# A change to a kernel

A Trainium2 kernel in raw Bass. Each change is traced through the code before it is run; then its result is given, and at the end why.

## The kernel

This version passes the check below. Lines that stand in the diff are not repeated here, as marked.

~~~python
from contextlib import ExitStack
import numpy as np
import concourse.bass as bass
from concourse import mybir
P = 128
QUAD = 32
TILES = 2
CHUNK = 4
GROUP = 4
# ... lines 10 to 24 stand in the diff
        if runs and v == runs[-1][0] + runs[-1][1]:
            runs[-1][1] += 1
        else:
            runs.append([v, 1, n])
    return runs
def dlrm_tower(nc, table, dense, ids, ids_t, W1, b1, W2, b2, W3, out):
    fp32, fp32r, int32 = mybir.dt.float32, mybir.dt.float32r, mybir.dt.int32
    ALU, ACT = mybir.AluOpType, mybir.ActivationFunctionType
    B, F = ids.shape
    D = dense.shape[1]
    N1, N2 = W2.shape
    V = F + 1
    KT = -(-F // 4)
    last_rows = (F - 4 * (KT - 1)) * QUAD
    NS = P * TILES
    PAIRS = B // NS
    UNITS = P // (GROUP * GROUPS_PER_UNIT)
# ... lines 42 to 48 stand in the diff
    TR = table[ON_CHIP[0]].shape[0]
    M = ROWS_AT_MOST // P
    TP = TR // M
    assert all(table[f].shape[0] == TR for f in ON_CHIP) and TP * M == TR
# ... lines 53 to 95 stand in the diff
        table_landed = [sem(f"table_landed{s}") for s in range(2)]
# ... lines 97 to 105 stand in the diff
        pads_zeroed = sem("pads_zeroed")
        onehot_ready = sem("onehot_ready")
        filled = [sem(f"filled{b}") for b in range(2)]
# ... lines 109 to 114 stand in the diff
        h2_ready = sem("h2_ready")
        y_ps_ready = sem("y_ps_ready")
# ... lines 117 to 199 stand in the diff
            pool.wait_ge(ident_zeroed, 1)
            nc.gpsimd.affine_select(out=ident[:], in_=ident[:], compare_op=ALU.not_equal, fill=1.0,
                                    base=0, pattern=[[-1, P]], channel_multiplier=1).then_inc(ident_ready, 1)
            nc.gpsimd.iota(row_id[:], pattern=[[1, M]], base=0, channel_multiplier=M).then_inc(row_id_ready, 1)
            def gather(s):
                for n, f in enumerate(gathered):
                    nc.gpsimd.indirect_dma_start(
                        out=rows[:, s, n, :], out_offset=None, in_=table[f],
# ... lines 208 to 220 stand in the diff
        def _(act):
            def copy(out_ap, in_ap):
                return nc.scalar.activation(out_ap, in_ap, ACT.Copy)
            def relu1(q, p, b):
                act.wait_ge(layer1_ready, (2 * q + p) * 2 + (b + 1))
                for c in (2 * b, 2 * b + 1):
                    last = nc.scalar.activation(h1[:, c, :], mlp_ps[b][:, c % 2, :], ACT.Relu, bias=bias1[:, c:c + 1])
                last.then_inc(h1_ready, 1)
            def relu2(q, p):
                act.wait_ge(layer2_ready, 2 * q + (p + 1))
# ... lines 231 to 252 stand in the diff
                relu1(PAIRS // 2 - 1, 1, b)
            relu2(PAIRS // 2 - 1, 1)
        @block.vector
# ... lines 256 to 308 stand in the diff
                for m in range(M):
                    for part in (table_hi, table_lo):
                        last = nc.tensor.matmul(looked_up[b], part[:, x, m, :], onehot[:, x % 2, m, :],
# ... lines 312 to 334 stand in the diff
                    at = h * P + (u * GROUPS_PER_UNIT + g) * GROUP
                    last = nc.tensor.matmul(gram_ps[:, g, 0:GROUP * F].rearrange("p (s g) -> p s g", s=GROUP),
                                            vecs[:, at:at + GROUP, :].rearrange("d s v -> d (s v)"),
                                            vecs[:, at:at + GROUP, 0:F], start=True, stop=True)
# ... lines 339 to 351 stand in the diff
                if m == 0:
                    pe.wait_ge(h1_ready, (2 * q + p) * 2 + 2)
                for c in range(C1):
                    last = nc.tensor.matmul(mlp_ps[m][:, 0, :], w2[:, c, m * P:(m + 1) * P], h1[:, c, :],
                                            start=(c == 0), stop=(c == C1 - 1))
                if m == C2 - 1:
                    last.then_inc(layer2_ready, 1)
            def layer3(q, p):
                pe.wait_ge(h2_ready, 2 * q + (p + 1))
                for m in range(C2):
# ... lines 362 to 387 stand in the diff
                layer1(PAIRS // 2 - 1, 1, c)
            for m in range(C2):
                layer2(PAIRS // 2 - 1, 1, m)
            layer3(PAIRS // 2 - 1, 1)
def kernel(**inputs):
    import concourse.bacc as bacc
    from concourse.bass_utils import run_bass_kernel_spmd
    nc = bacc.Bacc("TRN2", target_bir_lowering=False, num_devices=1)
    inputs["ids_t"] = np.asarray(inputs["ids"]).T[list(ON_CHIP)]
    arrays, aps = {}, {}
    for name, a in inputs.items():
        a = np.ascontiguousarray(a)
        arrays[f"in_{name}"] = a
        aps[name] = nc.dram_tensor(f"in_{name}", a.shape, mybir.dt.from_np(a.dtype), kind="ExternalInput").ap()
    B, F = inputs["ids"].shape
    out = nc.dram_tensor("out_y", (B, 1), mybir.dt.float32, kind="ExternalOutput").ap()
    dlrm_tower(nc, [aps[f"tbl_{f}"] for f in range(F)], aps["r_dense_features"], aps["ids"], aps["ids_t"],
               aps["W_top1"], aps["b_top1"], aps["W_top2"], aps["b_top2"], aps["W_top3"], out)
    return run_bass_kernel_spmd(nc, [arrays], core_ids=[0]).results[0]["out_y"]
~~~

## The check

Each version is built for the chip and then run in the instruction-level simulator with its race detector on. The run must end, and the outputs must be finite and agree with the reference within bounds. A version can fail by a data race, a semaphore race, a deadlock, NaN or inf, wrong values, a read of memory that it has not written, or a refusal by the build. The simulator fills memory that was never written with NaN and refuses most reads of bytes that still belong to an earlier tile.

## Change 1, to the kernel above

~~~diff
--- before.py
+++ after.py
@@ -10,15 +10,16 @@
 GROUPS_PER_UNIT = 16
 ROWS_AT_MOST = 1024
 SLOTS = 4
-ON_CHIP = (9, 14, 15, 16, 24, 25)
-CHUNK_VECTORS = [[0, 1, 2, 3], [4, 5, 6, 7], [10, 11, 12, 13], [17, 18, 19, 20], [21, 22, 23], [8, 26]]
+ON_CHIP = (14, 15, 16, 24, 25)
+DMA = 16
+CHUNK_VECTORS = [[0, 1, 2, 3], [4, 5, 6, 7], [8, 9, 10, 11], [17, 18, 19, 20], [21, 22, 23], [12, 13, 26]]
 DOT_BLOCKS = {0: (0, 1), 1: (2, 3)}
-STEPS = [("transpose 0", 0), ("transpose 0", 1), ("layer 1", 0), ("look up", 0), ("transpose 0", 2), ("look up", 1),
-         ("layer 1", 1), ("look up", 2), ("transpose 0", 3), ("look up", 3), ("transpose 0", 4), ("layer 1", 2),
-         ("look up", 4), ("transpose 0", 5), ("look up", 5), ("gram", 0), ("layer 1", 3),
+STEPS = [("transpose 0", 0), ("transpose 0", 1), ("look up", 0), ("look up", 1), ("layer 1", 0), ("transpose 0", 2),
+         ("look up", 2), ("layer 1", 1), ("transpose 0", 3), ("look up", 3), ("transpose 0", 4), ("look up", 4),
+         ("transpose 0", 5), ("layer 1", 2), ("gram", 0), ("layer 1", 3),
          ("transpose 1", 0), ("transpose 1", 1), ("gram", 1), ("transpose 1", 2), ("transpose 1", 3), ("layer 2", 0),
          ("transpose 1", 4), ("transpose 1", 5), ("layer 2", 1), ("gram", 2), ("layer 3", 0), ("gram", 3)]
-DMA = 16
+BUILD_AHEAD = {("transpose 1", 4): 0, ("layer 3", 0): 1}
 def runs_of(vectors):
     runs = []
     for n, v in enumerate(vectors):
@@ -42,7 +43,7 @@
     C1, C2 = N1 // P, N2 // P
     first_pair_row = D + F
     last_dense_row = first_pair_row + F * (F - 1) // 2
-    WEIGHT_DMAS = 4 + (F - 1) + 4
+    WEIGHT_DMAS = 6 + (F - 1) + 4
     gathered = [f for f in range(F) if f not in ON_CHIP]
     sources = gathered + [F]
     G, X = len(gathered), len(ON_CHIP)
@@ -53,43 +54,48 @@
     CHUNKS = len(CHUNK_VECTORS)
     assert sorted(sum(CHUNK_VECTORS, [])) == sources
     fills = [step for step in STEPS if step[0] in ("look up", "transpose 0", "transpose 1")]
-    PER_BANK = len(fills) // 2
-    assert len(fills) == X + 2 * CHUNKS == 2 * PER_BANK
-    def fill_no(kind, n):
-        at = fills.index((kind, n))
+    FILLS = len(fills)
+    assert FILLS == X + 2 * CHUNKS
+    def fill_no(p, kind, n):
+        at = p * FILLS + fills.index((kind, n))
         return at % 2, at // 2
+    def last_fill(p, kind, b):
+        return max(fill_no(p, *fill)[1] for fill in fills if fill[0] == kind and fill_no(p, *fill)[0] == b)
     with ExitStack() as ctx:
         def sb(name, shape, dt=fp32):
             return ctx.enter_context(nc.sbuf_tensor(name, shape, dt))
         def sem(name):
             return ctx.enter_context(nc.semaphore(name))
         ids_sb = sb("ids_sb", [P, SLOTS, F], int32)
-        rows = sb("rows", [P, SLOTS, len(sources), D])
+        rows = sb("rows", [P, SLOTS, G, D])
+        dense_rows = sb("dense_rows", [P, TILES, D])
         ids_wide = sb("ids_wide", [TP, X, NS], int32)
         row_id = sb("row_id", [TP, M], int32)
         onehot = sb("onehot", [TP, 2, M, NS], fp32r)
         table_hi = sb("table_hi", [TP, X, M, D], fp32r)
         table_lo = sb("table_lo", [TP, X, M, D], fp32r)
         vecs = sb("vecs", [D, NS, QUAD])
-        dense_t = sb("dense_t", [D, 2, NS])
-        dots = sb("dots", [P, 2, KT, NS])
+        dots = sb("dots", [P, KT + 1, NS])
+        dots_hi = sb("dots_hi", [P, KT + 1, NS], fp32r)
+        dots_lo = sb("dots_lo", [P, KT + 1, NS], fp32r)
         h1 = sb("h1", [P, C1, NS])
         h2 = sb("h2", [P, C2, NS])
-        y = sb("y", [1, B])
-        w_dots = sb("w_dots", [P, KT, N1])
-        w_dense = sb("w_dense", [D, 2, N1])
+        y = sb("y", [QUAD + 1, PAIRS // 2, NS])
+        w1_hi = sb("w1_hi", [P, KT + 1, N1], fp32r)
+        w1_lo = sb("w1_lo", [P, KT + 1, N1], fp32r)
         w2 = sb("w2", [P, C1, N2])
         w3 = sb("w3", [P, C2])
         bias1 = sb("bias1", [P, C1])
         bias2 = sb("bias2", [P, C2])
         ident = sb("ident", [P, P])
-        staging = [dots[0:TP, 1, 0:M * D // NS, :], h1[0:TP, 0:M * D // NS, :]]
+        staging = [dots[0:TP].rearrange("p k s -> p (k s)")[:, s * M * D:(s + 1) * M * D] for s in range(2)]
+        w1 = rows[:, 2:4].rearrange("p s g d -> p (s g d)")[:, 0:(KT + 2) * N1].rearrange("p (k n) -> p k n", n=N1)
         fill_ps = [ctx.enter_context(nc.psum_tensor(f"fill_ps{b}", [P, CHUNK, P], fp32)) for b in range(2)]
         gram_ps = ctx.enter_context(nc.psum_tensor("gram_ps", [P, GROUPS_PER_UNIT, P], fp32))
         mlp_ps = [ctx.enter_context(nc.psum_tensor(f"mlp_ps{b}", [P, 2, NS], fp32)) for b in range(2)]
         looked_up = [fill_ps[b][:].rearrange("d v s -> d (v s)")[:, 0:NS] for b in range(2)]
         ids_landed = [sem(f"ids_landed{s}") for s in range(SLOTS)]
-        dense_landed = [sem(f"dense_landed{s}") for s in range(SLOTS)]
+        dense_landed = [sem(f"dense_landed{h}") for h in range(TILES)]
         rows_landed = [sem(f"rows_landed{s}") for s in range(SLOTS)]
         gathers_begun = sem("gathers_begun")
         ids_wide_landed = sem("ids_wide_landed")
@@ -97,9 +103,10 @@
         table_hi_ready = sem("table_hi_ready")
         table_lo_ready = sem("table_lo_ready")
         weights_landed = sem("weights_landed")
-        w_dots_zeroed = sem("w_dots_zeroed")
-        w_dense_landed = sem("w_dense_landed")
-        w_dense_summed = sem("w_dense_summed")
+        w1_zeroed = sem("w1_zeroed")
+        w1_summed = sem("w1_summed")
+        w1_hi_ready = sem("w1_hi_ready")
+        w1_lo_ready = sem("w1_lo_ready")
         ident_zeroed = sem("ident_zeroed")
         ident_ready = sem("ident_ready")
         row_id_ready = sem("row_id_ready")
@@ -109,6 +116,9 @@
         moved = [sem(f"moved{b}") for b in range(2)]
         gram_ready = sem("gram_ready")
         dots_moved = [sem(f"dots_moved{e}") for e in range(2)]
+        split_hi = sem("split_hi")
+        split_lo = sem("split_lo")
+        dots_padded = sem("dots_padded")
         layer1_ready = sem("layer1_ready")
         h1_ready = sem("h1_ready")
         layer2_ready = sem("layer2_ready")
@@ -117,83 +127,72 @@
         y_moved = sem("y_moved")
         out_written = sem("out_written")
         ids_of = ids.rearrange("(q s p) f -> q s p f", s=SLOTS, p=P)
-        dense_of = dense.rearrange("(q s p) d -> q s p d", s=SLOTS, p=P)
+        dense_of = dense.rearrange("(i h p) d -> i h p d", h=TILES, p=P)
         def run_pairs(engine, pair):
-            pair(0, 0, False)
-            pair(0, 1, True)
-            with engine.Fori(1, PAIRS // 2) as q:
-                for p in range(2):
-                    pair(q, p, True)
+            pair(0, 0, first=True)
+            with engine.Fori(0, PAIRS // 2 - 1) as q:
+                pair(q, 1)
+                pair(q + 1, 0)
+            pair(PAIRS // 2 - 1, 1, last=True)
         def before(q, p):
             return (q, 0) if p else (q - 1, 1)
-        def move_fill(copy, b, kind, n, p):
+        def after(q, p):
+            return (q + 1, 0) if p else (q, 1)
+        def move_fill(copy, b, kind, n):
             if kind == "look up":
                 return copy(vecs[:, :, ON_CHIP[n]], looked_up[b])
             h = int(kind[-1])
             for f, m, at in runs_of(CHUNK_VECTORS[n]):
                 last = copy(vecs[:, h * P:(h + 1) * P, f:f + m].rearrange("d s v -> d v s"), fill_ps[b][:, at:at + m, :])
                 if f + m == V:
-                    last = copy(dense_t[:, p, h * P:(h + 1) * P], fill_ps[b][:, at + m - 1, :])
+                    last = copy(dots[:, KT, h * P:(h + 1) * P], fill_ps[b][:, at + m - 1, :])
             return last
-        def move_dots(copy, blocks, p, h, u):
+        def move_dots(copy, blocks, h, u):
             at = h * P + u * GROUP * GROUPS_PER_UNIT
             for s in blocks:
                 for r in range(4):
                     n = len(range(r, F, 4))
                     last = copy(
-                        dots[r * QUAD:(r + 1) * QUAD, p, 0:n, at + s:at + GROUP * GROUPS_PER_UNIT:GROUP]
+                        dots[r * QUAD:(r + 1) * QUAD, 0:n, at + s:at + GROUP * GROUPS_PER_UNIT:GROUP]
                         .rearrange("f k g -> f g k"),
                         gram_ps[s * QUAD:(s + 1) * QUAD, :, s * F + r:(s + 1) * F:4])
             return last
         block = ctx.enter_context(nc.Block())
         @block.sync
         def _(sp):
-            sp.dma_start(ids_sb[:, 0, :], ids_of[0, 0]).then_inc(ids_landed[0], DMA)
+            for s in range(SLOTS):
+                sp.dma_start(ids_sb[:, s, :], ids_of[0, s]).then_inc(ids_landed[s], DMA)
+                if s < TILES:
+                    sp.dma_start(dense_rows[:, s, :], dense_of[0, s]).then_inc(dense_landed[s], DMA)
+                if s < 2:
+                    sp.dma_start(staging[s], table[ON_CHIP[s]].rearrange("(p m) d -> p (m d)", m=M)).then_inc(table_landed[s], DMA)
             sp.dma_start(ids_wide[:], ids_t[:, 0:NS].partition_broadcast(TP)).then_inc(ids_wide_landed, DMA)
-            for x, f in enumerate(ON_CHIP):
-                if x >= 2:
-                    sp.wait_ge(table_lo_ready, x - 1)
-                sp.dma_start(staging[x % 2].rearrange("p a b -> p (a b)"),
-                             table[f].rearrange("(p m) d -> p (m d)", m=M)).then_inc(table_landed[x % 2], DMA)
-                if x < SLOTS:
-                    if x:
-                        sp.dma_start(ids_sb[:, x, :], ids_of[0, x]).then_inc(ids_landed[x], DMA)
-                    sp.dma_start(rows[:, x, G, :], dense_of[0, x]).then_inc(dense_landed[x], DMA)
-            sp.dma_start(w_dense[:, 0, :], W1[0:D, :]).then_inc(w_dense_landed, DMA)
-            sp.dma_start(w_dense[:, 1, :], W1[last_dense_row:last_dense_row + D, :]).then_inc(w_dense_landed, DMA)
-            sp.dma_start(w2[:], W2.rearrange("(c p) n -> p c n", p=P)).then_inc(weights_landed, DMA)
-            sp.dma_start(w3[:], W3.rearrange("(c p) o -> p (c o)", p=P), allow_slow_non_contiguous=True).then_inc(weights_landed, DMA)
-            sp.dma_start(bias1[:], b1.rearrange("(c p) -> p c", p=P), allow_slow_non_contiguous=True).then_inc(weights_landed, DMA)
-            sp.dma_start(bias2[:], b2.rearrange("(c p) -> p c", p=P), allow_slow_non_contiguous=True).then_inc(weights_landed, DMA)
-            sp.wait_ge(w_dots_zeroed, 1)
-            row = first_pair_row
-            for g in range(F - 1):
-                at, n = (g % 4) * QUAD, F - 1 - g
-                sp.dma_start(w_dots[at + g + 1:at + F, g // 4, :], W1[row:row + n, :]).then_inc(weights_landed, DMA)
-                row += n
-            for r in range(4):
-                at, n = r * QUAD + F, len(range(r, F, 4))
-                sp.dma_start(w_dots[at:at + 1, 0:n, :],
-                             W1[D + r:D + F:4, :].rearrange("(o k) n -> o k n", o=1)).then_inc(weights_landed, DMA)
-            def load_ids_wide(q, p):
-                sp.wait_ge(onehot_ready, (2 * q + p) * X)
-                at = (2 * q + p) * NS
-                source = ids_t[:, at:at + NS] if isinstance(q, int) else ids_t[:, bass.ds(at, NS)]
-                sp.dma_start(ids_wide[:], source.partition_broadcast(TP)).then_inc(ids_wide_landed, DMA)
-            load_ids_wide(0, 1)
+            for x in range(2, X):
+                sp.wait_ge(table_lo_ready, x - 1)
+                sp.dma_start(staging[x % 2], table[ON_CHIP[x]].rearrange("(p m) d -> p (m d)", m=M)).then_inc(table_landed[x % 2], DMA)
+            def load_pair(i, p, q_of_slots):
+                if q_of_slots is not None:
+                    for s in (2 * p, 2 * p + 1):
+                        sp.wait_ge(rows_landed[s], q_of_slots * (G * DMA))
+                        sp.dma_start(ids_sb[:, s, :], ids_of[bass.ds(q_of_slots, 1), s].rearrange("o p f -> (o p) f")).then_inc(ids_landed[s], DMA)
+                sp.wait_ge(onehot_ready, i * X)
+                cols = ids_t[:, i * NS:(i + 1) * NS] if isinstance(i, int) else ids_t[:, bass.ds(i * NS, NS)]
+                sp.dma_start(ids_wide[:], cols.partition_broadcast(TP)).then_inc(ids_wide_landed, DMA)
+                for h in range(TILES):
+                    (q, pp) = (0, 0) if isinstance(i, int) else before(q_of_slots, p)
+                    b, no = fill_no(pp, f"transpose {h}", CHUNKS - 1)
+                    sp.wait_ge(filled[b], q * FILLS + (no + 1))
+                    tile = dense_of[i, h] if isinstance(i, int) else dense_of[bass.ds(i, 1), h].rearrange("o p d -> (o p) d")
+                    sp.dma_start(dense_rows[:, h, :], tile).then_inc(dense_landed[h], DMA)
+            load_pair(1, 1, None)
             with sp.Fori(1, PAIRS // 2) as q:
                 for p in range(2):
-                    for h in range(TILES):
-                        s = 2 * p + h
-                        sp.wait_ge(rows_landed[s], q * (G * DMA))
-                        sp.dma_start(ids_sb[:, s, :], ids_of[bass.ds(q, 1), s].rearrange("o p f -> (o p) f")).then_inc(ids_landed[s], DMA)
-                        b, no = fill_no(f"transpose {h}", CHUNKS - 1)
-                        sp.wait_ge(filled[b], (2 * (q - 1) + p) * PER_BANK + (no + 1))
-                        sp.dma_start(rows[:, s, G, :], dense_of[bass.ds(q, 1), s].rearrange("o p d -> (o p) d")).then_inc(dense_landed[s], DMA)
-                    load_ids_wide(q, p)
+                    load_pair(2 * q + p, p, q)
             sp.wait_ge(y_moved, PAIRS)
-            sp.dma_start(out.rearrange("b o -> o b"), y[:], allow_slow_non_contiguous=True).then_inc(out_written, DMA)
-            sp.wait_ge(out_written, DMA)
+            out_of = out.rearrange("(q p s) o -> p (o q) s", p=2, s=NS)
+            for p in range(2):
+                sp.dma_start(out_of[p:p + 1], y[p * QUAD:p * QUAD + 1]).then_inc(out_written, DMA)
+            sp.wait_ge(out_written, 2 * DMA)
         @block.gpsimd
         def _(pool):
             nc.gpsimd.memset(ident[:], 0.0).then_inc(ident_zeroed, 1)
@@ -208,13 +207,15 @@
                         in_offset=bass.IndirectOffsetOnAxis(ap=ids_sb[:, s, f:f + 1], axis=0),
                     ).then_inc(rows_landed[s], DMA)
             for s in range(SLOTS):
+                if s == 2:
+                    pool.wait_ge(w1_lo_ready, 1)
                 pool.wait_ge(ids_landed[s], DMA)
                 gather(s)
             with pool.Fori(1, PAIRS // 2) as q:
                 for s in range(SLOTS):
                     pool.wait_ge(ids_landed[s], (q + 1) * DMA)
-                    b, no = fill_no(f"transpose {s % 2}", CHUNKS - 1)
-                    pool.wait_ge(filled[b], (2 * (q - 1) + s // 2) * PER_BANK + (no + 1))
+                    b, no = fill_no(s // 2, f"transpose {s % 2}", CHUNKS - 1)
+                    pool.wait_ge(filled[b], (q - 1) * FILLS + (no + 1))
                     pool.sem_inc(gathers_begun, 1)
                     gather(s)
         @block.scalar
@@ -231,22 +232,47 @@
                 for m in range(C2):
                     last = nc.scalar.activation(h2[:, m, :], mlp_ps[m][:, 0, :], ACT.Relu, bias=bias2[:, m:m + 1])
                 last.then_inc(h2_ready, 1)
-            def pair(q, p, mlp):
+            def split(q, p, h):
+                act.wait_ge(dots_moved[0], (2 * q + p) * (TILES * UNITS) + ((h + 1) * UNITS))
+                tile = slice(h * P, (h + 1) * P)
+                copy(dots_hi[:, :, tile], dots[:, :, tile]).then_inc(split_hi, 1)
+            def pair(q, p, first=False, last=False):
                 for kind, n in STEPS:
-                    if (kind, n) in fills and fill_no(kind, n)[0] == 1:
-                        act.wait_ge(filled[1], (2 * q + p) * PER_BANK + (fill_no(kind, n)[1] + 1))
-                        move_fill(copy, 1, kind, n, p).then_inc(moved[1], 1)
+                    if (kind, n) in fills:
+                        b, no = fill_no(p, kind, n)
+                        if b == 1:
+                            act.wait_ge(filled[1], q * FILLS + (no + 1))
+                            move_fill(copy, 1, kind, n).then_inc(moved[1], 1)
                     elif kind == "gram":
                         act.wait_ge(gram_ready, (2 * q + p) * (TILES * UNITS) + (n + 1))
-                        move_dots(copy, DOT_BLOCKS[1], p, n // UNITS, n % UNITS).then_inc(dots_moved[1], 1)
-                    elif kind == "layer 1" and n % 2 and mlp:
+                        move_dots(copy, DOT_BLOCKS[1], n // UNITS, n % UNITS).then_inc(dots_moved[1], 1)
+                        if n % UNITS == UNITS - 1:
+                            split(q, p, n // UNITS)
+                    elif kind == "layer 1" and n % 2 and not first:
                         relu1(*before(q, p), n // 2)
-                    elif (kind, n) == ("layer 2", C2 - 1) and mlp:
+                    elif (kind, n) == ("layer 2", C2 - 1) and not first:
                         relu2(*before(q, p))
+            act.dma_start(w1[:, KT, :], W1[0:D, :]).then_inc(weights_landed, DMA)
+            act.dma_start(w1[:, KT + 1, :], W1[last_dense_row:last_dense_row + D, :]).then_inc(weights_landed, DMA)
+            act.dma_start(w2[:], W2.rearrange("(c p) n -> p c n", p=P)).then_inc(weights_landed, DMA)
+            act.dma_start(w3[:], W3.rearrange("(c p) o -> p (c o)", p=P), allow_slow_non_contiguous=True).then_inc(weights_landed, DMA)
+            act.dma_start(bias1[:], b1.rearrange("(c p) -> p c", p=P), allow_slow_non_contiguous=True).then_inc(weights_landed, DMA)
+            act.dma_start(bias2[:], b2.rearrange("(c p) -> p c", p=P), allow_slow_non_contiguous=True).then_inc(weights_landed, DMA)
+            act.wait_ge(w1_zeroed, 1)
+            row = first_pair_row
+            for g in range(F - 1):
+                at, n = (g % 4) * QUAD, F - 1 - g
+                act.dma_start(w1[at + g + 1:at + F, g // 4, :], W1[row:row + n, :]).then_inc(weights_landed, DMA)
+                row += n
+            for r in range(4):
+                at, n = r * QUAD + F, len(range(r, F, 4))
+                act.dma_start(w1[at:at + 1, 0:n, :],
+                              W1[D + r:D + F:4, :].rearrange("(o k) n -> o k n", o=1)).then_inc(weights_landed, DMA)
             for x in range(X):
                 act.wait_ge(table_landed[x % 2], (x // 2 + 1) * DMA)
-                copy(table_hi[:, x].rearrange("p m d -> p (m d)"),
-                     staging[x % 2].rearrange("p a b -> p (a b)")).then_inc(table_hi_ready, 1)
+                copy(table_hi[:, x].rearrange("p m d -> p (m d)"), staging[x % 2]).then_inc(table_hi_ready, 1)
+            act.wait_ge(w1_summed, 1)
+            copy(w1_hi[:], w1[:, 0:KT + 1, :]).then_inc(w1_hi_ready, 1)
             act.wait_ge(weights_landed, WEIGHT_DMAS * DMA)
             run_pairs(act, pair)
             for b in range(2):
@@ -256,53 +282,67 @@
         def _(dve):
             def build_onehot(q, p, x):
                 if x >= 2:
-                    b, no = fill_no("look up", x - 2)
-                    dve.wait_ge(filled[b], (2 * q + p) * PER_BANK + (no + 1))
+                    b, no = fill_no(p, "look up", x - 2)
+                    dve.wait_ge(filled[b], q * FILLS + (no + 1))
                 nc.vector.tensor_tensor(
                     onehot[:, x % 2], ids_wide[:, x, :].unsqueeze(1).to_broadcast([TP, M, NS]),
                     row_id[:].unsqueeze(2).to_broadcast([TP, M, NS]), ALU.is_equal).then_inc(onehot_ready, 1)
             def move_y(q, p):
                 dve.wait_ge(y_ps_ready, 2 * q + (p + 1))
-                at = (2 * q + p) * NS
-                to = y[:, at:at + NS] if isinstance(q, int) else y[:, bass.ds(at, NS)]
+                to = y[p * QUAD:p * QUAD + 1, q, :] if isinstance(q, int) else \
+                    y[p * QUAD:p * QUAD + 1, bass.ds(q, 1), :].rearrange("o q s -> o (q s)")
                 nc.vector.tensor_scalar(to, mlp_ps[1][0:1, 1, :], 1.0, None, ALU.mult).then_inc(y_moved, 1)
-            def pair(q, p, mlp):
+            def split(q, p, h):
+                dve.wait_ge(split_hi, (2 * q + p) * TILES + (h + 1))
+                tile = slice(h * P, (h + 1) * P)
+                nc.vector.tensor_tensor(dots_lo[:, :, tile], dots[:, :, tile], dots_hi[:, :, tile].bitcast(fp32),
+                                        ALU.subtract).then_inc(split_lo, 1)
+            def pair(q, p, first=False, last=False):
                 for kind, n in STEPS:
-                    if (kind, n) in fills and fill_no(kind, n)[0] == 0:
-                        dve.wait_ge(filled[0], (2 * q + p) * PER_BANK + (fill_no(kind, n)[1] + 1))
-                        move_fill(nc.vector.tensor_copy, 0, kind, n, p).then_inc(moved[0], 1)
+                    if (kind, n) in fills:
+                        b, no = fill_no(p, kind, n)
+                        if b == 0:
+                            dve.wait_ge(filled[0], q * FILLS + (no + 1))
+                            move_fill(nc.vector.tensor_copy, 0, kind, n).then_inc(moved[0], 1)
                     elif kind == "gram":
                         dve.wait_ge(gram_ready, (2 * q + p) * (TILES * UNITS) + (n + 1))
-                        move_dots(nc.vector.tensor_copy, DOT_BLOCKS[0], p, n // UNITS, n % UNITS).then_inc(dots_moved[0], 1)
-                    elif kind == "layer 3" and mlp:
+                        move_dots(nc.vector.tensor_copy, DOT_BLOCKS[0], n // UNITS, n % UNITS).then_inc(dots_moved[0], 1)
+                        if n % UNITS == UNITS - 1:
+                            split(q, p, n // UNITS)
+                    elif kind == "layer 3" and not first:
                         move_y(*before(q, p))
-                    if (kind, n) == fills[0]:
-                        dve.wait_ge(ids_wide_landed, (2 * q + (p + 1)) * DMA)
-                        for x in range(2):
-                            build_onehot(q, p, x)
                     if kind == "look up" and n + 2 < X:
                         build_onehot(q, p, n + 2)
-            nc.vector.memset(w_dots[:], 0.0).then_inc(w_dots_zeroed, 1)
+                    if (kind, n) in BUILD_AHEAD and not last:
+                        if BUILD_AHEAD[kind, n] == 0:
+                            dve.wait_ge(ids_wide_landed, (2 * q + (p + 2)) * DMA)
+                        build_onehot(*after(q, p), BUILD_AHEAD[kind, n])
+            nc.vector.memset(w1[:, 0:KT, :], 0.0).then_inc(w1_zeroed, 1)
             nc.vector.memset(vecs[:, :, V:QUAD], 0.0).then_inc(pads_zeroed, 1)
             for x in range(X):
                 dve.wait_ge(table_hi_ready, x + 1)
-                nc.vector.tensor_tensor(table_lo[:, x].rearrange("p m d -> p (m d)"),
-                                        staging[x % 2].rearrange("p a b -> p (a b)"),
+                nc.vector.tensor_tensor(table_lo[:, x].rearrange("p m d -> p (m d)"), staging[x % 2],
                                         table_hi[:, x].rearrange("p m d -> p (m d)").bitcast(fp32),
                                         ALU.subtract).then_inc(table_lo_ready, 1)
-            dve.wait_ge(w_dense_landed, 2 * DMA)
-            nc.vector.tensor_tensor(w_dense[:, 0, :], w_dense[:, 0, :], w_dense[:, 1, :], ALU.add).then_inc(w_dense_summed, 1)
+            nc.vector.memset(dots[last_rows:P, KT - 1, :], 0.0).then_inc(dots_padded, 1)
+            dve.wait_ge(weights_landed, WEIGHT_DMAS * DMA)
+            nc.vector.tensor_tensor(w1[:, KT, :], w1[:, KT, :], w1[:, KT + 1, :], ALU.add).then_inc(w1_summed, 1)
+            dve.wait_ge(w1_hi_ready, 1)
+            nc.vector.tensor_tensor(w1_lo[:], w1[:, 0:KT + 1, :], w1_hi[:].bitcast(fp32), ALU.subtract).then_inc(w1_lo_ready, 1)
             dve.wait_ge(row_id_ready, 1)
+            dve.wait_ge(ids_wide_landed, DMA)
+            for x in range(2):
+                build_onehot(0, 0, x)
             run_pairs(dve, pair)
             move_y(PAIRS // 2 - 1, 1)
         @block.tensor
         def _(pe):
             def wait_bank(q, p, b, no):
-                if not (isinstance(q, int) and p == 0 and no == 0):
-                    pe.wait_ge(moved[b], (2 * q + p) * PER_BANK + no)
-            def look_up(q, p, x):
-                b, no = fill_no("look up", x)
-                if isinstance(q, int) and p == 0:
+                if not (isinstance(q, int) and q == 0 and no == 0):
+                    pe.wait_ge(moved[b], q * FILLS + no)
+            def look_up(q, p, x, first):
+                b, no = fill_no(p, "look up", x)
+                if first:
                     pe.wait_ge(table_lo_ready, x + 1)
                 pe.wait_ge(onehot_ready, (2 * q + p) * X + (x + 1))
                 wait_bank(q, p, b, no)
@@ -312,23 +352,24 @@
                                                 start=(m == 0 and part is table_hi), stop=(m == M - 1 and part is table_lo))
                 last.then_inc(filled[b], 1)
             def transpose(q, p, h, n):
-                b, no = fill_no(f"transpose {h}", n)
+                b, no = fill_no(p, f"transpose {h}", n)
                 s = 2 * p + h
                 if n == 0:
                     pe.wait_ge(rows_landed[s], (q + 1) * (G * DMA))
-                    pe.wait_ge(dense_landed[s], (q + 1) * DMA)
+                    pe.wait_ge(dense_landed[h], (2 * q + (p + 1)) * DMA)
                 wait_bank(q, p, b, no)
                 for at, v in enumerate(CHUNK_VECTORS[n]):
-                    last = nc.tensor.transpose(fill_ps[b][:, at, :], rows[:, s, sources.index(v), :], ident[:])
+                    source = dense_rows[:, h, :] if v == F else rows[:, s, gathered.index(v), :]
+                    last = nc.tensor.transpose(fill_ps[b][:, at, :], source, ident[:])
                 last.then_inc(filled[b], 1)
-            def gram(q, p, n):
+            def gram(q, p, n, first):
                 h, u = n // UNITS, n % UNITS
                 if u == 0:
                     for b in range(2):
-                        no = max(fill_no(kind, m)[1] for kind, m in STEPS[:STEPS.index(("gram", n))]
-                                 if (kind, m) in fills and fill_no(kind, m)[0] == b)
-                        pe.wait_ge(moved[b], (2 * q + p) * PER_BANK + (no + 1))
-                if not (isinstance(q, int) and p == 0 and n == 0):
+                        pe.wait_ge(moved[b], q * FILLS + (last_fill(p, f"transpose {h}", b) + 1))
+                        if h == 0:
+                            pe.wait_ge(moved[b], q * FILLS + (last_fill(p, "look up", b) + 1))
+                if not (first and n == 0):
                     for e in range(2):
                         pe.wait_ge(dots_moved[e], (2 * q + p) * (TILES * UNITS) + n)
                 for g in range(GROUPS_PER_UNIT):
@@ -339,13 +380,11 @@
                 last.then_inc(gram_ready, 1)
             def layer1(q, p, c):
                 if c == 0:
-                    for e in range(2):
-                        pe.wait_ge(dots_moved[e], (2 * q + (p + 1)) * (TILES * UNITS))
+                    pe.wait_ge(split_lo, (2 * q + (p + 1)) * TILES)
                 to, cols = mlp_ps[c // 2][:, c % 2, :], slice(c * P, (c + 1) * P)
-                nc.tensor.matmul(to, w_dense[:, 0, cols], dense_t[:, p, :], start=True, stop=False)
-                for k in range(KT):
-                    n = last_rows if k == KT - 1 else P
-                    last = nc.tensor.matmul(to, w_dots[0:n, k, cols], dots[0:n, p, k, :], start=False, stop=(k == KT - 1))
+                for k in range(KT + 1):
+                    for turn, (a, b) in enumerate(((w1_hi, dots_hi), (w1_hi, dots_lo), (w1_lo, dots_hi))):
+                        last = nc.tensor.matmul(to, a[:, k, cols], b[:, k, :], start=(k == turn == 0), stop=(k == KT and turn == 2))
                 if c % 2:
                     last.then_inc(layer1_ready, 1)
             def layer2(q, p, m):
@@ -362,26 +401,23 @@
                     last = nc.tensor.matmul(mlp_ps[1][0:1, 1, :], w3[:, m:m + 1], h2[:, m, :],
                                             start=(m == 0), stop=(m == C2 - 1))
                 last.then_inc(y_ps_ready, 1)
-            def pair(q, p, mlp):
-                if mlp and isinstance(q, int):
-                    pe.wait_ge(w_dense_summed, 1)
-                    pe.wait_ge(weights_landed, WEIGHT_DMAS * DMA)
+            def pair(q, p, first=False, last=False):
                 for kind, n in STEPS:
                     if kind == "look up":
-                        look_up(q, p, n)
+                        look_up(q, p, n, first)
                     elif kind in ("transpose 0", "transpose 1"):
                         transpose(q, p, int(kind[-1]), n)
                     elif kind == "gram":
-                        gram(q, p, n)
-                    elif mlp:
-                        if kind == "layer 1":
-                            layer1(*before(q, p), n)
-                        elif kind == "layer 2":
-                            layer2(*before(q, p), n)
-                        elif kind == "layer 3":
-                            layer3(*before(q, p))
+                        gram(q, p, n, first)
+                    elif kind == "layer 1" and not first:
+                        layer1(*before(q, p), n)
+                    elif kind == "layer 2" and not first:
+                        layer2(*before(q, p), n)
+                    elif kind == "layer 3" and not first:
+                        layer3(*before(q, p))
             pe.wait_ge(ident_ready, 1)
             pe.wait_ge(pads_zeroed, 1)
+            pe.wait_ge(dots_padded, 1)
             run_pairs(pe, pair)
             pe.wait_ge(y_moved, PAIRS - 1)
             for c in range(C1):
~~~

### Trace

1. Inventory in diff order.
 - Constants: five `ON_CHIP` tables, new `CHUNK_VECTORS`, new `STEPS`, `BUILD_AHEAD`.
 - Fill numbering: `fill_no(p, kind, n)` over `FILLS`, plus `last_fill`.
 - Buffers: `dense_rows`, single-buffered `dots` with row `KT`, `dots_hi/lo`, `w1_hi/lo`, `y` on partitions 0 and 32; `staging` aliases `dots`, `w1` aliases `rows[:, 2:4]`.
 - Semaphores: `dense_landed` per half; `w1_*`, `split_hi`, `split_lo`, `dots_padded`.
 - Loop rotated by one pair; SP gets `load_pair`; weights move to the ACT queue; gathers of slots 2 and 3 wait.
 - ACT and DVE gain `split`; one-hots are built ahead; layer 1 uses three fp32r products.

2. Shapes. `CHUNK_VECTORS` and `ON_CHIP` give F=26, V=27, G=21, X=5, KT=7, `last_rows`=64. Sorted chunks are 0–13, 17–23, 26, equal to `sources`. The steps hold 5+6+6=17 fills, so that assert holds.

3. Do odd fills break the banks? With 34 fills per q, each bank gets 17. For p=0, `at`=0..16, for p=1, 17..33; the next q restarts at bank 0 with base `q * FILLS`. `wait_bank` asks `moved[b] >= q*17 + no`, the previous move of that bank; only q=0, no=0 skips. For p=1, no is at least 8, so nothing else skips. Consistent on first, middle and last trips.

4. Space. Taking D=128, N1=512, N2=256 (C1=4, C2=2 from the `mlp_ps` indexing) and M=8, bytes per partition: ids_sb 416, rows 43008, dense_rows 1024, ids_wide 5120, row_id 32, onehot 16384, tables 40960, vecs 32768, the three dots 24576, h1 4096, h2 2048, w1_hi/lo 32768, w2 4096, w3, biases and ident about 544: 207840. `y` adds 2·B. The Trainium skill puts the usable space near 208 KiB, so B=2048 fits and leaves about 900. B is not printed, so no refusal follows from this.

5. Aliased `w1`: 9·512=4608 floats against 2·21·128=5376. The memset covers rows 0–6 and the first two DMAs rows 7 and 8; the remaining DMAs follow `act.wait_ge(w1_zeroed, 1)`. Increments are 6+25+4=35, matching `WEIGHT_DMAS`. DVE sums, ACT makes `w1_hi` after `w1_summed`, DVE makes `w1_lo` after `w1_hi_ready`, and the Pool gather into slot 2 has `pool.wait_ge(w1_lo_ready, 1)`. No reader of `w1` remains then.

6. Aliased `staging`: 2·1024 floats fill all 8·256 of `dots`. Does the memset of `dots[64:128, 6, :]` hit a pending read of `staging[1]`? ACT's reads finish under `table_hi_ready` 5; DVE's own x=3 read precedes in queue order, and the x=4 subtract lies between. The Trainium skill describes VectorE as strict FIFO with a pipeline flush after each op, and this is a read followed by a write. Later ACT writes to `dots` follow `w1_summed`, after those reads.

7. Uninitialised `dots`? r=0,1 write 7 columns, r=2,3 write 6; the missing partitions 64–127 of k=6 are the memset. Gram partitions 27–31 come from zeroed `vecs` pads. Row 7 comes from vector 26 in chunk 5, whose runs are (12,2,0) and (26,1,2). All read bytes are written.

8. One-hots and `ids_wide`. Pair 0 makes 5 increments; SP reloads after `onehot_ready >= 5`; build-ahead waits for landing 32. For pair 2, SP waits 10 and DVE needs 48. Onehot slot 0 is rewritten after gram 0's `gram_ready`, after look up 4 in PE order. No cycle appears, and the last pair skips its build.

9. `dense_rows`: load i waits for `filled` of pair i−1's chunk 5 of that half; PE waits `dense_landed[h] >= (2q+p+1)*16`. In the SP program this follows the `ids_wide` load, so DVE's wait at ("transpose 1", 4) can be met. Gathers use `(q-1)*17+no+1` with p=s//2, the slot's own previous transposes.

10. Single-buffered `dots`, across pairs. Layer 1 chunk 0 waits `split_lo` for the previous pair's two halves and precedes chunk 5 and gram 0 on PE. New writes to `dots` therefore follow both splits. `dots_hi` is rewritten after gram 1, which PE runs after layer 1 chunk 3. `move_y` precedes gram 3 on DVE, so `split_lo` also covers `mlp_ps[1]`.

11. Output: DVE writes partition 0 or 32, both quadrant starts. SP waits for `y_moved` of all pairs, then two DMAs total 32. Layer 1 reads `w1_hi/lo` after `split_lo`, which DVE raises after making `w1_lo`.

12. The split inside one pair. ACT runs `move_dots(copy, DOT_BLOCKS[1], ...).then_inc(dots_moved[1], 1)`, eight activations into `dots`, then `split`: `act.wait_ge(dots_moved[0], ...)` and `copy(dots_hi[:, :, tile], dots[:, :, tile])`. What orders ACT's own writes before this read? For pair 0, h=0: n=0's move is covered, because gram 1 on PE waits `dots_moved[1] >= 1` and ACT waits `gram_ready >= 2`. For n=1, ACT writes samples of the second half of the tile, raises `dots_moved[1]` to 2, and waits `dots_moved[0] >= 2`, which DVE raises.

13. Can that DVE wait imply ACT's move finished? DVE's chain to 2 is `gram_ready >= 2` plus its own copies of blocks 0 and 1. No wait on `dots_moved[1]` enters it. If DVE is already done, ACT's read of `dots` issues directly behind ACT's last write of the same bytes.

14. Does the ACT queue order suffice? The Trainium skill calls ScalarE's queue strict FIFO, yet on the Vector engine page warns that a same-engine read-after-write with no semaphore read stale data, ScalarE's accumulator used as the next `scale` among the cases, and says AWS's compiler treats such a pair as needing a semaphore. The kernel itself waits on Pool's own `ident_zeroed` before reading `ident`. The pair here is write then read with no completion wait, in both halves of every pair: h=1 repeats it after n=3.

15. DVE's own side differs: its subtract waits `split_hi`, which ACT raises after waiting on DVE's `dots_moved[0]`, so DVE's writes are ordered. That contrast leaves ACT's last move as the one open link.

16. Weighing. Fill counts, aliases, one-hot and dense loads close on printed waits, and no cycle turned up. The open access is ACT's `dots_hi` copy reading ACT's just-issued `dots` writes, with the only wait on the other engine's semaphore. It recurs on every pair and lacks a semaphore on any schedule, so a race report is forecast; if same-queue order is credited, the version would probably pass.

Verdict before the run: it fails with a data race (chance of passing: 36 in 100).

### Result

The version failed with a data race.

~~~text
RaceCondition: Single-core race (core 0)
WRITE(dots) without proper synchronization with prior op READ(dots) which is DVE instruction #6, but this WRITE is only synchronized with DVE instructions through #5.
Prior Instruction I-1141 : DVE TensorTensor wait:S[table_hi_ready]>=4 out=[dt.float32r@table_lo_set+3072:[[5120, 125], [1, 1024]]] in=[dt.float32@dots_set+1024:[[2048, 125], [1, 1024]], dt.float32@table_hi_set+3072:[[5120, 125], [1, 1024]]] op=AluOpType.subtract  update:S[table_lo_ready]++1
Current Instruction I-1144 : DVE Memset out=[dt.float32@dots_set+132608:[[2048, 64], [1, 256]]] mode=Const constant=0  update:S[dots_padded]++1
~~~

## Trying a fix

The message sets DVE's x=3 subtract, #6, which reads `staging[1]`, against the `dots_padded` memset. The byte offsets are 1024 and 132608 - 131072 + 4608 style tensor addresses, but the code settles the overlap: `staging[1]` is floats 1024 to 2047 of `dots`, row 6 is 1536 to 1791. Two memsets precede the subtracts, so #5 is x=2. SP waited for `table_lo_ready` 3 before loading x=4, ACT and DVE follow, and nothing proves #6 complete. Aliasing `staging` with `dots` set this off; step 6 credited queue order. DVE must wait for its own `table_lo_ready`; X retires both aliases before the reuse. The same slip is in ACT's `split`, which reads `dots` just written by ACT and needs `dots_moved[1]`, as step 12 suspected.

~~~diff
--- before.py
+++ after.py
@@ -234,5 +234,6 @@
                 last.then_inc(h2_ready, 1)
             def split(q, p, h):
-                act.wait_ge(dots_moved[0], (2 * q + p) * (TILES * UNITS) + ((h + 1) * UNITS))
+                for e in range(2):
+                    act.wait_ge(dots_moved[e], (2 * q + p) * (TILES * UNITS) + ((h + 1) * UNITS))
                 tile = slice(h * P, (h + 1) * P)
                 copy(dots_hi[:, :, tile], dots[:, :, tile]).then_inc(split_hi, 1)
@@ -325,4 +326,5 @@
                                         table_hi[:, x].rearrange("p m d -> p (m d)").bitcast(fp32),
                                         ALU.subtract).then_inc(table_lo_ready, 1)
+            dve.wait_ge(table_lo_ready, X)
             nc.vector.memset(dots[last_rows:P, KT - 1, :], 0.0).then_inc(dots_padded, 1)
             dve.wait_ge(weights_landed, WEIGHT_DMAS * DMA)
~~~

The wait for X = 5 puts every table subtract before the memset, and the loop in `split` puts ACT's own moves before its copy. Both counts are reached by instructions already issued, so neither wait can deadlock: five subtracts, and (h + 1) * UNITS moves per half beyond earlier pairs. Space is unchanged. The remaining reuses of `dots`, `dots_hi`, `rows` and `onehot` recount as ordered. The risk is a fault hidden in the left-out lines or in numerical bounds. Chance of passing: 82 in 100.

The patched version passed the check.

The run confirms that the reported race is gone and that nothing else fails the check; it was not run on a chip. The patch cures the fault, though `X - 1` would have covered the x=3 read: `X` also makes the memset wait for the disjoint x=4 subtract. No part of the change is lost. The `split` hunk was not tested alone. "The byte offsets" is false: 132608 is in elements, 64·2048 + 6·256, and 4608 has no part in it.

## Why change 1 failed

The deciding rule is the message's: queue order alone does not order a later DVE write after an earlier DVE read of the same bytes; a wait on a completion count does. Before the change no memset wrote `dots`, and the second half of `staging` lay in `h1`.

On a chip the Trainium skill's Vector page points to no harm, as a model: a write starting in another quadrant than the last SBUF output is held until all earlier Vector instructions finish, and this one starts at partition 64 after outputs at 0. Not run. So message and page disagree.

The trace in hindsight. Right class, wrong cause. Step 6 decided it: it named the exact pair, then closed it with "DVE's own x=3 read precedes in queue order" and "the x=4 subtract lies between". Neither is a completion wait.

Step 15's "the one open link" is false: the memset left a link open too, and it is the one that the message reports. Step 16 repeats this with "The open access is ACT's `dots_hi` copy", and its claim that the aliases "close on printed waits" fails on the `staging` alias of step 6. Step 13's "No wait on `dots_moved[1]` enters it" holds only for the value 2: gram 1's wait for 1 does enter, as step 12 says.

The ACT doubt of steps 12 to 14 is settled neither by the message nor by the run: the patched version no longer has it, since `split` there waits for `dots_moved[e]` of both engines. In step 4, M=8 is the printed `ROWS_AT_MOST // P`, and rows of 1024 elements, M·D, bear out D=128.

To carry over. When two views share bytes and an engine writes through one what it has read through the other, find the semaphore value showing that the last overlapping read finished; the race detector here did not accept queue order or an instruction in between.
